# A change to a kernel

A Trainium2 kernel in raw Bass. Each change is traced through the code before it is run; then its result is given, and at the end why.

## The inputs

From the reference program:

~~~python
kernel_name = 'mk_macaron_d1_jaxref_r8_d0baf5'
~~~

The reference program's inputs, by name, type and shape:

~~~text
L0_attn_x: float32 [4, 1024, 128]
L0_attn_w_q12: float32 [128, 256]
L0_attn_w_k12: float32 [128, 256]
L0_attn_w_v: float32 [128, 128]
L0_attn_lambda_q1: float32 [128]
L0_attn_lambda_k1: float32 [128]
L0_attn_lambda_q2: float32 [128]
L0_attn_lambda_k2: float32 [128]
L0_ffn_Wr: float32 [8, 128]
L0_ffn_br: float32 [8]
L0_ffn_W1: float32 [8, 512, 128]
L0_ffn_b1: float32 [8, 512]
L0_ffn_W2: float32 [8, 128, 512]
L0_ffn_b2: float32 [8, 128]
L0_ffn_gamma: float32 [128]
L0_ffn_beta: float32 [128]
~~~

## The kernel

This version passes the check below. Parts that the changes do not touch are left out, as marked.

~~~python
import concourse.bass as bass
from concourse import mybir
from contextlib import ExitStack
F32 = mybir.dt.float32
F32R = mybir.dt.float32r
I32 = mybir.dt.int32
ALU = mybir.AluOpType
ACT = mybir.ActivationFunctionType
AX_X = mybir.AxisListType.X
PE, DVE = mybir.EngineType.PE, mybir.EngineType.DVE
P = 128
class Steps:
# ... lines 13 to 16 left out
    def then(self, ins):
        ins.then_inc(self.sem, 1)
        self.n += 1
        self.eng.wait_ge(self.sem, self.start + self.n)
def macaron_kernel(nc, x_in, w_q12, w_k12, w_v, lq1, lk1, lq2, lk2, Wr, br, W1, b1, W2, b2, gamma, beta, out):
    BATCHES, S, D = x_in.shape
    E, F, _ = W1.shape
    TB = S // P
    NT = BATCHES * TB
    N = BATCHES * S
    FC = F // P
    PAIRS = 2 * TB
# ... lines 29 to 34 left out
    SCALE = float(D) ** -0.25
# ... lines 36 to 43 left out
    with ctx:
        def sb(name, cols, dt=F32, parts=P):
            return ctx.enter_context(nc.sbuf_tensor(name, [parts, cols], dt))
        def sem(name):
            return ctx.enter_context(nc.semaphore(name))
        banks = ctx.enter_context(nc.psum_tensor("banks", [P, 8 * 512], F32))
        def bank(i, a=0, b=512):
# ... lines 51 to 56 left out
        biases = sb("biases", E * BIAS)
        gammab, betab = sb("gammab", D), sb("betab", D)
        brb = sb("brb", E)
        brt = sb("brt", E * TB)
        wrT = sb("wrT", E)
        wr = tgt[0:E, 0:D]
        b1r = tgt[0:E * FC, 6 * D:7 * D]
        qkw, wv = sb("qkw", 4 * D), sb("wv", D)
        ident, ones, upper = sb("ident", P), sb("ones", P), sb("upper", P)
# ... lines 66 to 72 stand in the diff
        G = E * TB
        lg, eq, oh1, oh2, cnt, pos, run = (sb(n, G) for n in ("lg", "eq", "oh1", "oh2", "cnt", "pos", "run"))
        first, segm = sb("first", G), sb("segm", G)
        m1, m2, kk, ex, den = (sb(n, TB) for n in ("m1", "m2", "kk", "ex", "den"))
        wts = sb("wts", NT * 2)
        slotf, slot = sb("slotf", 2 * TB), sb("slot", 2 * 2 * TB, I32)
        carry, base = sb("carry", E), sb("base", E)
        carry_i = sb("carry_i", E, I32)
        tile128 = sb("tile128", NT, parts=1)
        ntile, tend, onesE = sb("ntile", E, parts=1), sb("tend", E, parts=1), sb("onesE", E, parts=1)
        sidx = sb("sidx", SLOTS, parts=1)
        weights_at = sb("weights_at", SLOTS, I32, parts=1)
        biases_at = sb("biases_at", SLOTS, I32, parts=1)
        row_of = sb("row_of", SLOTS, I32, parts=1)
        padrows = sb("padrows", ROW)
        xh, xl = sb("xh", 2 * P, F32R), sb("xl", 2 * P, F32R)
        zb = sb("zb", PAIRS * D)
        xn = sb("xn", TB * D)
# ... lines 91 to 99 left out
            at[0] += n
            return scratch[:, at[0] - n:at[0]]
        xt, hs, hT, ys = lent(RING * ROW), lent(2 * F), lent(2 * F), lent(RING * D)
        cmp1, cmp2 = lent(E * NT)[0:1, :], lent(SLOTS * E)[0:1, :]
        eidf, offf, roff = (lent(SLOTS)[0:1, :] for _ in range(3))
        raw1, raw2 = scratch[:, 0:E * F], scratch[:, E * F:2 * E * F]
        mx, nb = sb("mx", 2 * TB), sb("nb", 2 * TB)
        l1, l2 = sb("l1", TB), sb("l2", TB)
        r1, r2, cc = sb("r1", TB), sb("r2", TB), sb("cc", TB)
# ... lines 109 to 122 stand in the diff
            "xl_ready", "h_ps", "h_sb", "hT_ps", "hT_sb", "y_ps", "y_sb", "z_used", "xn_ready",
            "xnT_ps", "xnT_sb", "proj_ps", "proj_act", "proj_dve", "v_ps", "v_sb",
            "s_ps", "nb_ready", "p_ready", "diff_ready", "dT_ps", "dT_sb", "oT_ps", "oT_sb", "o_ps",
            "values_added", "beta_added", "ss_ready", "so_ready", "x_done", "stored"))
        x_loaded = [sem(f"x_loaded{b}") for b in range(BATCHES)]
        xt_loaded = [sem(f"xt_loaded{r}") for r in range(RING)]
        rows_sent = [sem(f"rows_sent{par}") for par in range(2)]
        went_by = sem("went_by")
        z_loaded = [sem(f"z_loaded{h}") for h in range(2)]
        y_sent = [sem(f"y_sent{r}") for r in range(RING)]
        def cols(t, i, n):
            return t[:, i * n:(i + 1) * n] if isinstance(i, int) else t[:, bass.ds(i * n, n)]
        x_v = x_in.rearrange("b (p j) d -> b p (j d)", p=P)
        out_v = out.rearrange("b (p j) d -> b p (j d)", p=P)
# ... lines 137 to 143 stand in the diff
        xt_v = xt.rearrange("p (r c) -> p r c", r=RING)
        def by_expert(t):
            return t[:, :].rearrange("p (e t) -> p e t", e=E)
        def by_tile(t):
            return t[:, :].rearrange("p (e t) -> p t e", e=E)
        def over_experts(t):
            return t[:, :].unsqueeze(2).broadcast_to([P, TB, E])
        def over_tiles(t):
            return t[:, :].unsqueeze(2).broadcast_to([P, E, TB])
        def expert_offsets(eng, table, step, at, s, n):
            _, values = nc.values_load_multi_w_load_instructions(
# ... lines 155 to 161 stand in the diff
                eng.wait_ge(sem, v)
            eng.sem_inc(went_by, 1)
        block = ctx.enter_context(nc.Block())
        @block.sync
        def _(sp):
            for b in range(BATCHES):
                sp.dma_start(x[:, b * TB * D:(b + 1) * TB * D], x_v[b]).then_inc(x_loaded[b], 16)
            sp.dma_start(raw2.rearrange("d (e f) -> d e f", e=E), W2.rearrange("e d f -> d e f")).then_inc(w_loaded, 16)
            def experts(p):
                if p == 0:
                    sp.wait_ge(masks_made, 1)
# ... lines 173 to 178 left out
                for par in range(2):
                    sp.wait_ge(rows_sent[par], 16 * PAIRS * BATCHES // 2 * (p + 1))
# ... lines 181 to 214 left out
        def _(pool):
            steps = Steps(pool, pool_step)
# ... lines 217 to 219 left out
            pool.memset(nhalf[:, :], -0.5)
# ... lines 221 to 223 left out
            pool.iota(dest[:, :], [[2 * S, BATCHES], [2, TB], [1, 2]], base=0, channel_multiplier=2 * TB)
            pool.iota(base[:, :], [[REGION, E]], base=0, channel_multiplier=0, allow_small_or_imprecise_dtypes=True)
            pool.iota(first[:, :], [[-1, E], [0, TB]], base=E, channel_multiplier=0, allow_small_or_imprecise_dtypes=True)
            pool.iota(tile128[:, :], [[P, NT]], base=0, channel_multiplier=0, allow_small_or_imprecise_dtypes=True)
            steps.then(pool.iota(sidx[:, :], [[1, SLOTS]], base=0, channel_multiplier=0, allow_small_or_imprecise_dtypes=True))
            pool.affine_select(out=ident[:, :], in_=ident[:, :], compare_op=ALU.not_equal, fill=1.0, base=0,
                               pattern=[[-1, P]], channel_multiplier=1)
            pool.affine_select(out=upper[:, :], in_=upper[:, :], compare_op=ALU.is_gt, fill=0.0, base=0,
                               pattern=[[1, P]], channel_multiplier=-1)
            pool.iota(padrows[:, D:ROW].bitcast(I32), [[0, 1]], base=2 * N, channel_multiplier=1)
            steps.then(pool.affine_select(out=by_expert(segm), in_=by_expert(segm), compare_op=ALU.not_equal, fill=0.0, base=0,
                                          pattern=[[0, E], [1, TB]], channel_multiplier=0))
            pool.nop().then_inc(masks_made, 1)
# ... lines 237 to 243 stand in the diff
                    xb = x[:, b * TB * D:(b + 1) * TB * D].rearrange("p (j d) -> p j d", j=TB)
                    pool.tensor_tensor(xb, xb, betab[:, :].unsqueeze(1).broadcast_to([P, TB, D]), ALU.add).then_inc(beta_added, 1)
            def scatter(p, b, par, tiles=range(TB)):
                if tiles[0] == 0:
                    wait_apart(pool, (slots_ready, BATCHES * p + b + 1), (rows_copied, BATCHES * p + b + 1))
                for j in tiles:
                    for k in range(2):
                        pool.indirect_dma_start(rows, bass.IndirectOffsetOnAxis(slot_v[:, par, j, k:k + 1], 0),
                                                rowbuf_v[:, par, j, k, :], None).then_inc(rows_sent[par], 16)
            def experts(p):
                def send(lap, r):
                    wait_apart(pool, (y_sb, SLOTS * p + lap * RING + r + 1))
                    pool.indirect_dma_start(results, bass.IndirectOffsetOnAxis(xt_v[:, r, D:ROW].bitcast(I32), 0),
# ... lines 257 to 261 left out
            def value_scale(b, g):
                pool.wait_ge(ss_ready, GROUPS * b + g + 1)
                part = slice(g * QG, (g + 1) * QG)
                steps.then(pool.tensor_scalar(so[:, part], ss[:, part], OUT_GAIN / D, OUT_GAIN * EPS, ALU.mult, ALU.add))
                steps.then(pool.tensor_tensor(so[:, part], so[:, part], nhalf[:, 0:QG], ALU.pow))
                pool.tensor_tensor(so[:, part], so[:, part], r1[:, part], ALU.mult).then_inc(so_ready, 1)
# ... lines 268 to 292 left out
            scatter(1, BATCHES - 2, 0, range(TB // 2))
            value_scale(BATCHES - 1, 1)
            rstd(n)
            assert n == 4 * BATCHES - 1
            scatter(1, BATCHES - 2, 0, range(TB // 2, TB))
            scatter(1, BATCHES - 1, 1)
            add_beta(1)
            experts(1)
            for b in range(BATCHES):
# ... lines 302 to 309 stand in the diff
            for i, l in enumerate((lq1, lk1, lq2, lk2)):
                act.dma_start(lamv[:, i:i + 1], l.rearrange("(d a) -> d a", a=1)).then_inc(small_loaded, 16)
# ... lines 312 to 318 stand in the diff
                    act.wait_ge(wT_ps, 2 * g + 1)
# ... lines 320 to 325 stand in the diff
                act.activation(rowbuf_v[:, par, :, 1, 0:D], rb, ACT.Copy)
                act.activation(cols(tgt, b, TB * D).rearrange("p (j d) -> p j d", j=TB), rb, ACT.Copy).then_inc(rows_copied, 1)
            def copy_tgtT(a, i):
                act.wait_ge(tgtT_ps, 2 * a + i + 1)
                act.activation(tgtT[:, i * 512:(i + 1) * 512], bank(7), ACT.Copy).then_inc(tgtT_sb, 1)
            def gap(a):
                act.wait_ge(gap_ready, a + 1)
                act.activation(ex[:, :], ex[:, :], ACT.Exp).then_inc(gap_exp, 1)
            def experts(p):
# ... lines 335 to 364 left out
            def copy_v(b, i):
                act.wait_ge(v_ps, 2 * b + i + 1)
                act.activation(v[:, i * 512:(i + 1) * 512], bank(7), ACT.Copy).then_inc(v_sb, 1)
# ... lines 368 to 372 left out
                               banks[:, 4 * 512:6 * 512].rearrange("p (k q) -> p k q", k=TB), ACT.Copy).then_inc(dT_sb, 1)
            def o_copy(b, g):
                act.wait_ge(oT_ps, GROUPS * b + g + 1)
                act.activation(oT[:, :], bank(6), ACT.Copy).then_inc(oT_sb, 1)
            def squares(b, g):
                act.wait_ge(o_ps, GROUPS * b + g + 1)
                for q in range(QG):
                    i = g * QG + q
# ... lines 381 to 387 stand in the diff
                        act.wait_ge(nb_ready, 2 * t + m + 1)
                        if m == 0 and t >= 3:
                            act.wait_ge(dT_ps, t - 2)
                        if m == 1 and t >= 2:
                            act.wait_ge(diff_ready, t - 1)
                        act.activation(pp, banks[:, 2 * m * 512:(2 * m + 2) * 512], ACT.Exp,
                                       bias=nb[:, 2 * i + m:2 * i + m + 1], scale=SCALE,
                                       accum_out=ll[:, i:i + 1]).then_inc(p_ready, 1)
                last, after = b > 0, b < BATCHES - 1
                a = BATCHES + b - 1
                for i in range(TB):
                    probabilities(i)
                    if last and i == 0:
                        dT_copy(b - 1, TB - 1)
                    if last and i == 2:
                        o_copy(b - 1, 1)
                    if last and i == 3:
                        squares(b - 1, 1)
                    if i >= 2:
# ... lines 407 to 419 stand in the diff
                    copy_proj(b + 1)
# ... lines 421 to 446 stand in the diff
            def three(o, ah, al, bh, bl):
# ... lines 448 to 456 stand in the diff
                pe.wait_ge(w_loaded, 32)
                for g in experts:
                    if g >= 2:
                        pe.wait_ge(w1_sb, g - 1)
                        pe.wait_ge(w2_sb, g - 1)
                    for c in range(FC):
                        k = g * FC + c
                        ins = pe.transpose(bank(g % 2, c * P, (c + 1) * P), raw1[:, k * D:(k + 1) * D], ident[:, :])
                    ins.then_inc(wT_ps, 1)
                    for c in range(FC):
                        k = g * FC + c
                        ins = pe.transpose(bank(2 + g % 2, c * P, (c + 1) * P), raw2[:, k * P:(k + 1) * P], ident[:, :])
                    ins.then_inc(wT_ps, 1)
            def turn_rows(a, par, i):
                pe.wait_ge(rows_ready, a + 1)
                if i:
                    pe.wait_ge(tgtT_sb, 2 * a + 1)
                for j in range(4):
                    ins = pe.transpose(bank(7, j * P, (j + 1) * P), rowbuf_v[:, par, 4 * i + j, 0, 0:D], ident[:, :])
                ins.then_inc(tgtT_ps, 1)
            def logits(a):
                pe.wait_ge(tgtT_sb, 2 * a + 2)
                lo = bank(7, 0, G).rearrange("p (e t) -> p e t", e=E)
                for j in range(TB):
                    ins = pe.matmul(lo[:, :, j], tgtT[:, j * P:(j + 1) * P], wrT[:, :], start=True, stop=True)
                ins.then_inc(logits_ps, 1)
            def prefix(a):
                pe.wait_ge(cnt_ready, a + 1)
                pe.matmul(bank(7, 0, G), upper[:, :], cnt[:, :], start=True, stop=True)
                pe.matmul(bank(7, G, 2 * G), ones[:, :], cnt[:, :], start=True, stop=True).then_inc(prefix_ps, 1)
            def route(a, par):
                for i in range(2):
                    turn_rows(a, par, i)
                logits(a)
                prefix(a)
# ... lines 492 to 548 left out
            def turn_xn(b):
                pe.wait_ge(xn_ready, b + 1)
                if b:
                    pe.wait_ge(dT_sb, TB * b - 2)
                for t in range(TB):
                    ins = pe.transpose(bank(4 + t // 4, (t % 4) * P, (t % 4 + 1) * P), xn[:, t * D:(t + 1) * D], ident[:, :])
                ins.then_inc(xnT_ps, 1)
            def project(b):
                pe.wait_ge(xnT_sb, b + 1)
                for m in range(8):
# ... lines 559 to 561 left out
                    elif b:
                        pe.wait_ge(p_ready, 2 * TB * b - 1 + m // 2)
                    pe.matmul(bank(m % 4), qkw[:, (m // 2) * D:(m // 2 + 1) * D], xnT[:, h], start=True, stop=True).then_inc(proj_ps, 1)
            def project_v(b, i):
                if i:
                    pe.wait_ge(v_sb, 2 * b + 1)
# ... lines 568 to 587 left out
            def values(b, g, half):
                if half == 0:
                    pe.wait_ge(dT_sb, TB * b + (g + 1) * QG)
                    pe.wait_ge(v_sb, 2 * b + 2)
# ... lines 592 to 603 left out
            def attention(b):
                last, after = b > 0, b < BATCHES - 1
                a = BATCHES + b - 1
                pe.wait_ge(proj_act, 4 * b + 4)
                pe.wait_ge(proj_dve, 4 * b + 4)
                for i in range(TB):
                    scores(b, i)
                    if last and i == 0:
                        turn(b - 1, TB - 1)
                    if last and i in (1, 2):
                        values(b - 1, 1, i - 1)
                    if last and i == 3:
                        turn_back(b - 1, 1)
                        if b > 1:
                            pe.wait_ge(slots_ready, a)
                    if i >= 2:
                        turn(b, i - 2)
                    if i in (3, 4):
# ... lines 622 to 646 stand in the diff
                    weights(range((b - 1) * E // 2, b * E // 2))
            pe.wait_ge(lam_in, 1)
            pe.matmul(bank(5, 0, 2), ones[:, :], lamp[:, :], start=True, stop=True).then_inc(lam_ps, 1)
            pe.wait_ge(w1_sb, E)
            pe.wait_ge(w2_sb, E)
            pe.wait_ge(lam_exp, 1)
            pe.wait_ge(table_ready, 1)
            experts(0)
            turn_xn(0)
            project(0)
            for b in range(BATCHES):
                attention(b)
            turn(BATCHES - 1, TB - 1)
            for half in range(2):
                values(BATCHES - 1, 1, half)
            turn_back(BATCHES - 1, 1)
            pe.wait_ge(slots_ready, 2 * BATCHES - 1)
            route(2 * BATCHES - 1, 1)
            pe.wait_ge(table_ready, 2)
            experts(1)
# ... lines 667 to 678 stand in the diff
                dve.tensor_tensor(lamp[:, 1:2], lamv[:, 2:3], lamv[:, 3:4], ALU.mult).then_inc(lam_in, 1)
            def weights(experts):
                for g in experts:
                    dve.wait_ge(w_half, g + 1)
                    dve.tensor_tensor(w1l[:, g * F:(g + 1) * F], bank(g % 2), w1h[:, g * F:(g + 1) * F].bitcast(F32),
                                      ALU.subtract).then_inc(w1_sb, 1)
            def minus_lambda():
                dve.wait_ge(lam_exp, 1)
                steps.then(dve.tensor_tensor(nlam[:, :], lame[:, 1:2], lame[:, 0:1], ALU.subtract))
                steps.then(dve.tensor_scalar(nlam[:, :], nlam[:, :], -LAMBDA_INIT, None, ALU.add))
            def linked(ins):
                ins.then_inc(dve_step, 1)
                steps.n += 1
                wait_apart(dve, (dve_step, steps.start + steps.n))
            def tile_stats(st, src, tiles=range(TB)):
                for j in tiles:
                    ins = dve.bn_stats(st[:, j * 6:(j + 1) * 6], src(j))
                return ins
            def batch_stats(st, n):
# ... lines 698 to 708 stand in the diff
                return xn[:, j * D:(j + 1) * D]
            def x_stats(b, n):
                if n:
# ... lines 712 to 723 stand in the diff
            def choose(a):
                dve.wait_ge(lg_read, a + 1)
                for m, oh in ((m1, oh1), (m2, oh2)):
                    steps.then(dve.tensor_reduce(m[:, :], by_tile(lg), AX_X, ALU.max))
                    steps.then(dve.tensor_tensor(by_tile(eq), by_tile(lg), over_experts(m), ALU.is_equal))
                    steps.then(dve.tensor_tensor(eq[:, :], eq[:, :], first[:, :], ALU.mult))
                    steps.then(dve.tensor_reduce(kk[:, :], by_tile(eq), AX_X, ALU.max))
                    steps.then(dve.tensor_tensor(by_tile(oh), by_tile(eq), over_experts(kk), ALU.is_equal))
                    if oh is oh1:
                        steps.then(dve.scalar_tensor_tensor(lg[:, :], oh1[:, :], -3.0e38, lg[:, :], ALU.mult, ALU.add))
# ... lines 734 to 740 stand in the diff
                steps.then(dve.reciprocal(den[:, :], den[:, :]))
                dve.tensor_copy(w[:, :, 0], den[:, :])
                dve.tensor_tensor(w[:, :, 1], ex[:, :], den[:, :], ALU.mult)
                dve.wait_ge(prefix_ps, a + 1)
                steps.then(dve.tensor_tensor_scan(run[:, :], segm[:, :], bank(7, G, 2 * G), 0.0, ALU.mult, ALU.add))
                steps.then(dve.tensor_tensor(pos[:, :], run[:, :], bank(7, G, 2 * G), ALU.subtract))
                steps.then(dve.tensor_tensor(pos[:, :], pos[:, :], bank(7, 0, G), ALU.add))
                steps.then(dve.tensor_tensor(by_expert(pos), by_expert(pos), over_tiles(carry), ALU.add))
                steps.then(dve.tensor_tensor(carry[:, :], carry[:, :], by_expert(run)[:, :, TB - 1], ALU.add))
                sv = slotf[:, :].rearrange("p (t k) -> p t k", k=2)
                for k, oh in enumerate((oh1, oh2)):
# ... lines 752 to 759 stand in the diff
            def table():
                dve.tensor_copy(carry_i[:, :], carry[:, :])
                steps.then(dve.tensor_tensor(carry[:, :], carry[:, :], base[:, :], ALU.subtract))
                c1 = cmp1[:, :].rearrange("p (e t) -> p e t", e=E)
                steps.then(dve.tensor_tensor(c1, carry[0:1, :].unsqueeze(2).broadcast_to([1, E, NT]),
                                             tile128[:, :].unsqueeze(1).broadcast_to([1, E, NT]), ALU.is_gt))
                steps.then(dve.tensor_reduce(ntile[:, :], c1, AX_X, ALU.add))
                steps.then(dve.tensor_tensor_scan(tend[:, :], onesE[:, :], ntile[:, :], 0.0, ALU.mult, ALU.add))
                c2 = cmp2[:, :].rearrange("p (s e) -> p s e", e=E)
                steps.then(dve.tensor_tensor(c2, sidx[:, :].unsqueeze(2).broadcast_to([1, SLOTS, E]),
                                             tend[:, :].unsqueeze(1).broadcast_to([1, SLOTS, E]), ALU.is_ge))
                steps.then(dve.tensor_reduce(eidf[:, :], c2, AX_X, ALU.add))
                steps.then(dve.tensor_tensor(c2, c2, ntile[:, :].unsqueeze(1).broadcast_to([1, SLOTS, E]), ALU.mult))
                steps.then(dve.tensor_reduce(offf[:, :], c2, AX_X, ALU.add))
                steps.then(dve.tensor_tensor(offf[:, :], sidx[:, :], offf[:, :], ALU.subtract))
                steps.then(dve.tensor_scalar(offf[:, :], offf[:, :], float(P), None, ALU.mult))
                steps.then(dve.scalar_tensor_tensor(roff[:, :], eidf[:, :], float(REGION), offf[:, :], ALU.mult, ALU.add))
                dve.tensor_scalar(row_of[:, :], roff[:, :], float(E * REGION), None, ALU.min)
                dve.tensor_scalar(weights_at[:, :], eidf[:, :], float(E - 1), float(F), ALU.min, ALU.mult)
                steps.then(dve.tensor_scalar(biases_at[:, :], eidf[:, :], float(E - 1), float(BIAS), ALU.min, ALU.mult))
                dve.tensor_copy(carry[:, :], base[:, :]).then_inc(table_ready, 1)
            def experts(p):
                def later(s, n):
                    return p > 0 or not isinstance(s, int) or s >= n
                def x_rest(s, u):
                    g, k = SLOTS * p + s, u % 2
                    dve.wait_ge(xh_ready, g + 1)
                    dve.tensor_tensor(xl[:, k * P:(k + 1) * P], bank(k, 0, P), xh[:, k * P:(k + 1) * P].bitcast(F32),
                                      ALU.subtract).then_inc(xl_ready, 1)
                def relu(s, u):
# ... lines 790 to 793 left out
                    for c in range(FC):
                        ins = dve.tensor_scalar(hT[:, k * F + c * P:k * F + (c + 1) * P], bank(4 + k, c * P, (c + 1) * P),
                                                biases[:, c:][:, bass.ds(b_at[u], 1)], 0.0, ALU.add, ALU.max)
                    ins.then_inc(hT_sb, 1)
                def add_b2(s, u):
# ... lines 799 to 803 left out
                    dve.tensor_tensor(ys[:, r * D:(r + 1) * D], bank(6 + k, 0, D), biases[:, FC:][:, bass.ds(b_at[u], D)], ALU.add).then_inc(y_sb, 1)
# ... lines 805 to 825 left out
            def merge_tiles(p, b, tiles):
                h = tiles[0] * 2 // TB
                dve.wait_ge(z_loaded[h], 16 * (BATCHES * p + b + 1))
                def w(j, k):
                    c = (b * TB + j) * 2 + k
                    return wts[:, c:c + 1]
                for j in tiles:
                    c = (b * TB + j) * D
                    ins = dve.scalar_tensor_tensor(xn_tile(j), zb[:, 2 * j * D:(2 * j + 1) * D], w(j, 0), tgt[:, c:c + D], ALU.mult, ALU.add)
                steps.then(ins)
                for j in tiles:
                    ins = dve.scalar_tensor_tensor(xn_tile(j), zb[:, (2 * j + 1) * D:(2 * j + 2) * D], w(j, 1), xn_tile(j), ALU.mult, ALU.add)
                if (tiles[-1] + 1) * 2 % TB == 0:
                    ins.then_inc(z_used, 1)
                    dve.wait_ge(z_used, 2 * (BATCHES * p + b) + h + 1)
                else:
                    steps.then(ins)
                return tile_stats(st_r, xn_tile, tiles)
            def merge_center(n):
                dve.wait_ge(ln_stats, n + 1)
                for j in range(TB):
                    ins = dve.scalar_tensor_tensor(xn_tile(j), xn_tile(j), mv[n % 2][:, j, 0:1], gammab[:, :], ALU.subtract, ALU.mult)
                steps.then(ins)
            def merge_add(p, b, n):
                dve.wait_ge(ln_rstd, n + 1)
                dve.wait_ge(beta_added, BATCHES * p + b + 1)
                for j in range(TB):
                    xj = x_tile(b)(j)
                    ins = dve.scalar_tensor_tensor(xj, xn_tile(j), rs[n % 2][:, j:j + 1], xj, ALU.mult, ALU.add)
                if p:
                    ins.then_inc(x_done, 1)
                    dve.wait_ge(x_done, b + 1)
                else:
                    steps.then(ins)
            def merge(p, b, n):
                for h in range(2):
                    ins = merge_tiles(p, b, range(h * TB // 2, (h + 1) * TB // 2))
                linked(ins)
# ... lines 864 to 871 stand in the diff
                    dve.tensor_copy(qk[:, m * 512:(m + 1) * 512], bank(m % 4)).then_inc(proj_dve, 1)
            def add_values(b, g):
                dve.wait_ge(so_ready, GROUPS * b + g + 1)
                for q in range(QG):
                    i = g * QG + q
                    xi = x_tile(b)(i)
                    ins = dve.scalar_tensor_tensor(xi, bank(6, q * P, (q + 1) * P), so[:, i:i + 1], xi, ALU.mult, ALU.add)
                ins.then_inc(values_added, 1)
                dve.wait_ge(values_added, GROUPS * b + g + 1)
            def attention(b, n):
                def maxima(i):
                    for m in range(2):
# ... lines 884 to 886 left out
                        dve.tensor_scalar(nb[:, c], mx[:, c], -SCALE, None, ALU.mult).then_inc(nb_ready, 1)
                def difference(i):
                    c = slice(i, i + 1)
                    dve.wait_ge(p_ready, 2 * (TB * b + i) + 2)
                    dve.reciprocal(r1[:, c], l1[:, c])
                    steps.then(dve.reciprocal(r2[:, c], l2[:, c]))
                    steps.then(dve.tensor_scalar(cc[:, c], l1[:, c], r2[:, c], nlam[:, 0:1], ALU.mult, ALU.mult))
                    pp = p1[(TB * b + i) % 3]
                    dve.scalar_tensor_tensor(pp, p2[i % 2], cc[:, c], pp, ALU.mult, ALU.add).then_inc(diff_ready, 1)
                last, after = b > 0, b < BATCHES - 1
                a = BATCHES + b - 1
                for i in range(TB):
# ... lines 899 to 925 stand in the diff
                    choose(a)
                if after:
                    copy_proj(b + 1, (1, 3))
                difference(TB - 1)
                if after:
                    copy_proj(b + 1, (5, 7))
                add_values(b, 0)
                if last:
                    place(a, b - 1)
                return n
# ... lines 936 to 944 stand in the diff
                if 0 < b < 3:
                    weights(range((b - 1) * E // 2, b * E // 2))
            minus_lambda()
            table()
            experts(0)
# ... lines 950 to 963 stand in the diff
                merge(1, b, n + 1 + b)
_INS = ['L0_attn_x', 'L0_attn_w_q12', 'L0_attn_w_k12', 'L0_attn_w_v', 'L0_attn_lambda_q1', 'L0_attn_lambda_k1',
        'L0_attn_lambda_q2', 'L0_attn_lambda_k2', 'L0_ffn_Wr', 'L0_ffn_br', 'L0_ffn_W1', 'L0_ffn_b1', 'L0_ffn_W2',
        'L0_ffn_b2', 'L0_ffn_gamma', 'L0_ffn_beta']
_OUTS = [((4, 1024, 128), 'float32')]
def kernel(**inputs):
    import numpy as _np
    import concourse.bacc as _bacc
# ... lines 972 to 985 left out
~~~

## The check

Each version is built for the chip and then run in the instruction-level simulator with its race detector on. The run must end, and the outputs must be finite and agree with the reference within bounds. A version can fail by a data race, a semaphore race, a deadlock, NaN or inf, wrong values, a read of memory that it has not written, or a refusal by the build. The simulator fills memory that was never written with NaN and refuses most reads of bytes that still belong to an earlier tile. The race detector takes semaphore waits and drains, with what follows from them, as order. Queue order serves between TensorE's matmuls and transposes, except in the row-tile case below; on another engine it does not order a compute instruction's write after an earlier compute instruction's read, whatever the distance. It also counts as data races, when nothing orders them, two engines on one PSUM bank and 32-partition quadrant, reads included; two matmuls from different row tiles of one tiling mode into one bank and quadrant; and two Pool instructions in which different Q7 cores both read or both write the same 16 partitions, the cores being counted from each operand's start partition. A wait on an engine's compute instruction covers its earlier compute instructions. Most reads of SBUF or PSUM bytes last written under another tensor's name are refused, padding included.

## Change 1, to the kernel above

~~~diff
--- before.py
+++ after.py
@@ -66,7 +66,7 @@
         lamv, lamp, lame, nlam = sb("lamv", 4), sb("lamp", 2), sb("lame", 2), sb("nlam", 1)
         nhalf = sb("nhalf", TB)
         st_x, st_r = sb("st_x", TB * 6), sb("st_r", TB * 6)
-        mv2, rs2 = sb("mv", 2 * TB * 2), sb("rs", 2 * TB)
+        mv2, rs2, nm2 = sb("mv", 2 * TB * 2), sb("rs", 2 * TB), sb("nm", 2 * TB)
         rowbuf = sb("rowbuf", 2 * TB * 2 * ROW)
         dest = sb("dest", NT * 2, I32)
         tgtT = sb("tgtT", TB * P)
@@ -109,14 +109,14 @@
         oT = sb("oT", QG * P)
         sq = oT
         ss, so = sb("ss", TB), sb("so", TB)
-        (w_loaded, small_loaded, masks_made, pool_step, dve_step, wT_ps, w_half, w1_sb, w2_sb, wr_ps,
+        (router_loaded, router_ready, w_loaded, small_loaded, masks_made, pool_step, dve_step, wT_ps, w_half, w1_sb, w2_sb, wr_ps,
          lam_in, lam_ps, lam_exp, ln_stats, ln_rstd, rows_ready, rows_copied, tgtT_ps, tgtT_sb, logits_ps, lg_read,
          gap_ready, gap_exp, cnt_ready, prefix_ps, slots_ready, table_ready, pads_sent,
          xT_ps, xh_ready, xl_ready, h_ps, h_sb, hT_ps, hT_sb, y_ps, y_sb,
          z_used, xn_ready, xnT_ps, xnT_sb, proj_ps, proj_act, proj_dve,
          v_ps, v_sb, s_ps, nb_ready, p_ready, diff_ready, dT_ps, dT_sb, oT_ps, oT_sb, o_ps, values_added, beta_added,
          ss_ready, so_ready, x_done, stored) = (sem(n) for n in (
-            "w_loaded", "small_loaded", "masks_made", "pool_step", "dve_step", "wT_ps", "w_half",
+            "router_loaded", "router_ready", "w_loaded", "small_loaded", "masks_made", "pool_step", "dve_step", "wT_ps", "w_half",
             "w1_sb", "w2_sb", "wr_ps", "lam_in", "lam_ps", "lam_exp", "ln_stats", "ln_rstd", "rows_ready",
             "rows_copied", "tgtT_ps", "tgtT_sb", "logits_ps", "lg_read", "gap_ready", "gap_exp", "cnt_ready",
             "prefix_ps", "slots_ready", "table_ready", "pads_sent", "xT_ps", "xh_ready",
@@ -137,7 +137,7 @@
         results_v = results.rearrange("(b p j) d -> b p (j d)", p=P, b=BATCHES)
         rowbuf_v = rowbuf[:, :].rearrange("p (a j k r) -> p a j k r", a=2, j=TB, k=2)
         mv = [mv2[:, i * 2 * TB:(i + 1) * 2 * TB].rearrange("p (j c) -> p j c", c=2) for i in range(2)]
-        rs = [rs2[:, i * TB:(i + 1) * TB] for i in range(2)]
+        rs, nm = ([t[:, i * TB:(i + 1) * TB] for i in range(2)] for t in (rs2, nm2))
         bias_v = biases[:, :].rearrange("p (e c) -> p e c", e=E)
         dest_v = dest[:, :].rearrange("p (t k) -> p t k", k=2)
         slot_v = slot[:, :].rearrange("p (a j k) -> p a j k", a=2, k=2)
@@ -155,7 +155,7 @@
                 table[0:1, s:s + n] if isinstance(s, int) else table[0:1, bass.ds(s, n)], engines=[eng], min_val=0, max_val=(E - 1) * step,
                 skip_runtime_bounds_check_because="VectorE clamps the table to the last expert")
             return {at + i: value for i, value in enumerate(values)}
-        N_SMALL = 13
+        N_SMALL = 10
         GROUPS = TB // QG
         def wait_apart(eng, *waits):
             for sem, v in waits:
@@ -237,7 +237,9 @@
             def rstd(n):
                 wait_apart(pool, (ln_stats, n + 1))
                 steps.then(pool.tensor_scalar(rs[n % 2], mv[n % 2][:, :, 1], EPS, 0.0, ALU.add, ALU.add))
-                pool.tensor_tensor(rs[n % 2], rs[n % 2], nhalf[:, :], ALU.pow).then_inc(ln_rstd, 1)
+                steps.then(pool.tensor_tensor(rs[n % 2], rs[n % 2], nhalf[:, :], ALU.pow))
+                steps.then(pool.tensor_tensor(nm[n % 2], mv[n % 2][:, :, 0], rs[n % 2], ALU.mult))
+                pool.tensor_scalar(nm[n % 2], nm[n % 2], -1.0, 0.0, ALU.mult, ALU.add).then_inc(ln_rstd, 1)
             def add_beta(p):
                 pool.wait_ge(rows_ready, BATCHES * (p + 1))
                 for b in range(BATCHES):
@@ -302,8 +304,9 @@
                 rstd(4 * BATCHES + b)
         @block.scalar
         def _(act):
-            act.dma_start(wr[:, :], Wr).then_inc(small_loaded, 16)
-            act.dma_start(brb[:, :], br.partition_broadcast(P)).then_inc(small_loaded, 16)
+            act.dma_start(wr[:, :], Wr).then_inc(router_loaded, 16)
+            act.dma_start(b1r, b1.rearrange("e (c f) -> (e c) f", f=P)).then_inc(router_loaded, 16)
+            act.dma_start(brb[:, :], br.partition_broadcast(P)).then_inc(router_loaded, 16)
             act.dma_start(qkw[:, 0:2 * D], w_q12).then_inc(small_loaded, 16)
             act.dma_start(qkw[:, 2 * D:4 * D], w_k12).then_inc(small_loaded, 16)
             act.dma_start(wv[:, :], w_v).then_inc(small_loaded, 16)
@@ -312,7 +315,6 @@
             act.dma_start(gammab[:, :], gamma.partition_broadcast(P)).then_inc(small_loaded, 16)
             act.dma_start(betab[:, :], beta.partition_broadcast(P)).then_inc(small_loaded, 16)
             act.dma_start(bias_v[:, :, FC:BIAS], b2.partition_broadcast(P)).then_inc(small_loaded, 16)
-            act.dma_start(b1r, b1.rearrange("e (c f) -> (e c) f", f=P)).then_inc(small_loaded, 16)
             act.dma_start(raw1.rearrange("f (g d) -> f g d", d=D), W1.rearrange("e (c f) d -> f (e c) d", f=P)).then_inc(w_loaded, 16)
             def weights(experts):
                 for g in experts:
@@ -320,6 +322,19 @@
                     act.activation(w1h[:, g * F:(g + 1) * F], bank(g % 2), ACT.Copy).then_inc(w_half, 1)
                     act.wait_ge(wT_ps, 2 * g + 2)
                     act.activation(w2T[:, g * F:(g + 1) * F], bank(2 + g % 2), ACT.Copy).then_inc(w2_sb, 1)
+            def normalise(dst, b, n):
+                act.wait_ge(ln_rstd, n + 1)
+                for j in range(TB):
+                    c = (b * TB + j) * D
+                    ins = act.activation(dst(j), x[:, c:c + D], ACT.Identity, scale=rs[n % 2][:, j:j + 1], bias=nm[n % 2][:, j:j + 1])
+                return ins
+            def make_rows(p, b, n):
+                par, sent = b % 2, BATCHES // 2 * p + b // 2
+                if sent:
+                    act.wait_ge(rows_sent[par], 16 * PAIRS * sent)
+                normalise(lambda j: rowbuf_v[:, par, j, 0, 0:D], b, n).then_inc(rows_ready, 1)
+            def make_xn(b, n):
+                normalise(lambda j: xn[:, j * D:(j + 1) * D], b, n).then_inc(xn_ready, 1)
             def copy_rows(p, b, par):
                 act.wait_ge(rows_ready, BATCHES * p + b + 1)
                 rb = rowbuf_v[:, par, :, 0, 0:D]
@@ -381,7 +396,7 @@
                     ins = act.activation(sq[:, q * D:(q + 1) * D], bank(6, q * P, (q + 1) * P), ACT.Square,
                                          scale=r1[:, i:i + 1], accum_out=ss[:, i:i + 1])
                 ins.then_inc(ss_ready, 1)
-            def attention(b):
+            def attention(b, n):
                 def probabilities(i):
                     t = TB * b + i
                     for m, (pp, ll) in enumerate(((p1[t % 3], l1), (p2[t % 2], l2))):
@@ -407,13 +422,17 @@
                         dT_copy(b, i - 2)
                     if i in (3, 4):
                         copy_v(b, i - 3)
+                    if last and i == 5:
+                        make_rows(1, b - 1, n + after)
+                    if after and i == 6:
+                        make_xn(b + 1, n + after + last)
+                    if last and i == 6:
+                        copy_tgtT(a, 0)
+                if last:
+                    copy_tgtT(a, 1)
                 o_copy(b, 0)
-                if last:
-                    copy_tgtT(a, 0)
                 if after:
                     copy_xnT(b + 1)
-                if last:
-                    copy_tgtT(a, 1)
                 squares(b, 0)
                 dT_copy(b, TB - 2)
                 if after:
@@ -421,26 +440,32 @@
                 if last:
                     gap(a)
                     copy_rows(1, b - 1, (b - 1) % 2)
-            def route(p, b, par):
+                return n + 2 * after + last
+            def route(p, b, par, n):
+                make_rows(p, b, n)
                 copy_rows(p, b, par)
                 for i in range(2):
                     copy_tgtT(BATCHES * p + b, i)
                 gap(BATCHES * p + b)
-            for b in range(BATCHES):
-                route(0, b, b % 2)
+            act.wait_ge(wr_ps, 1)
+            for b in range(BATCHES):
+                route(0, b, b % 2, b)
                 if 0 < b < 3:
                     weights(range((b - 1) * E // 2, b * E // 2))
             act.wait_ge(lam_ps, 1)
             act.activation(lame[:, :], bank(5, 0, 2), ACT.Exp).then_inc(lam_exp, 1)
             experts(0)
+            n = BATCHES + 1
+            make_xn(0, n)
             copy_xnT(0)
             copy_proj(0)
-            for b in range(BATCHES):
-                attention(b)
+            n += 1
+            for b in range(BATCHES):
+                n = attention(b, n)
             dT_copy(BATCHES - 1, TB - 1)
             o_copy(BATCHES - 1, 1)
             squares(BATCHES - 1, 1)
-            route(1, BATCHES - 1, 1)
+            route(1, BATCHES - 1, 1, n)
             experts(1)
         @block.tensor
         def _(pe):
@@ -448,9 +473,9 @@
                 pe.matmul(o, ah, bh, start=True, stop=False)
                 pe.matmul(o, ah, bl, start=False, stop=False)
                 return pe.matmul(o, al, bh, start=False, stop=True)
-            def small_weights():
+            def router_weights():
                 pe.wait_ge(masks_made, 1)
-                pe.wait_ge(small_loaded, 16 * N_SMALL)
+                pe.wait_ge(router_loaded, 48)
                 pe.transpose(bank(4, 0, E), wr[:, :], ident[0:E, 0:E])
                 pe.transpose(bank(4, E, E + E * FC), b1r, ident[0:E * FC, 0:E * FC]).then_inc(wr_ps, 1)
             def weights(experts):
@@ -622,25 +647,24 @@
                         project_v(b, i - 3)
                     if i in (6, 7):
                         values(b, 0, i - 6)
+                    if last and i in (6, 7):
+                        pe.wait_ge(v_sb, 2 * b + 2)
+                        turn_rows(a, (b - 1) % 2, i - 6)
                 if last:
-                    pe.wait_ge(v_sb, 2 * b + 2)
-                    turn_rows(a, (b - 1) % 2, 0)
+                    logits(a)
                 if after:
                     turn_xn(b + 1)
-                if last:
-                    turn_rows(a, (b - 1) % 2, 1)
                 turn_back(b, 0)
                 if after:
                     pe.wait_ge(xnT_sb, b + 2)
                 turn(b, TB - 2)
-                if last:
-                    logits(a)
                 if after:
                     project(b + 1)
                 if last:
                     pe.wait_ge(lg_read, a + 1)
                     prefix(a)
-            small_weights()
+            router_weights()
+            pe.wait_ge(router_ready, 1)
             for b in range(BATCHES):
                 route(b, b % 2)
                 if 0 < b < 3:
@@ -667,12 +691,15 @@
         @block.vector
         def _(dve):
             steps = Steps(dve, dve_step)
-            def small_weights():
+            def router_weights():
                 dve.wait_ge(wr_ps, 1)
                 dve.tensor_copy(wrT[:, :], bank(4, 0, E))
                 dve.tensor_copy(bias_v[:, :, 0:FC], bank(4, E, E + E * FC).rearrange("p (e c) -> p e c", e=E))
                 dve.tensor_copy(by_expert(brt), over_tiles(brb))
-                dve.tensor_copy(carry[:, :], base[:, :])
+                dve.tensor_copy(carry[:, :], base[:, :]).then_inc(router_ready, 1)
+                dve.wait_ge(router_ready, 1)
+            def small_weights():
+                dve.wait_ge(small_loaded, 16 * N_SMALL)
                 dve.tensor_scalar(gammab[:, :], gammab[:, :], 0.5, None, ALU.mult)
                 dve.tensor_scalar(betab[:, :], betab[:, :], 0.5, None, ALU.mult)
                 dve.tensor_tensor(lamp[:, 0:1], lamv[:, 0:1], lamv[:, 1:2], ALU.mult)
@@ -698,11 +725,6 @@
                 for j in range(TB):
                     ins = dve.bn_aggr(mv[n % 2][:, j, :], st[:, j * 6:(j + 1) * 6])
                 ins.then_inc(ln_stats, 1)
-            def normalise(dst, src, n):
-                dve.wait_ge(ln_rstd, n + 1)
-                for j in range(TB):
-                    ins = dve.tensor_scalar(dst(j), src(j), mv[n % 2][:, j, 0:1], rs[n % 2][:, j:j + 1], ALU.subtract, ALU.mult)
-                return ins
             def x_tile(b):
                 return lambda j: x[:, (b * TB + j) * D:(b * TB + j + 1) * D]
             def xn_tile(j):
@@ -712,12 +734,6 @@
                     dve.wait_ge(ln_stats, n)
                 linked(tile_stats(st_x, x_tile(b)))
                 batch_stats(st_x, n)
-            def make_rows(p, b, n):
-                par, sent = b % 2, BATCHES // 2 * p + b // 2
-                if sent:
-                    dve.wait_ge(rows_sent[par], 16 * PAIRS * sent)
-                normalise(lambda j: rowbuf_v[:, par, j, 0, 0:D], x_tile(b), n)
-                dve.tensor_copy(rowbuf_v[:, par, :, :, D].bitcast(I32), dest_v[:, b * TB:(b + 1) * TB, :]).then_inc(rows_ready, 1)
             def read_logits(a):
                 dve.wait_ge(logits_ps, a + 1)
                 dve.tensor_tensor(lg[:, :], bank(7, 0, G), brt[:, :], ALU.add).then_inc(lg_read, 1)
@@ -734,7 +750,10 @@
                 dve.tensor_tensor(cnt[:, :], oh1[:, :], oh2[:, :], ALU.add).then_inc(cnt_ready, 1)
                 dve.tensor_tensor(ex[:, :], m2[:, :], m1[:, :], ALU.subtract).then_inc(gap_ready, 1)
             def place(a, b):
-                par = b % 2
+                par, sent = b % 2, a // 2
+                if sent:
+                    dve.wait_ge(rows_sent[par], 16 * PAIRS * sent)
+                dve.tensor_copy(rowbuf_v[:, par, :, :, D].bitcast(I32), dest_v[:, b * TB:(b + 1) * TB, :])
                 dve.wait_ge(gap_exp, a + 1)
                 steps.then(dve.tensor_scalar(den[:, :], ex[:, :], 1.0, None, ALU.add))
                 w = wts[:, b * 2 * TB:(b + 1) * 2 * TB].rearrange("p (t k) -> p t k", k=2)
@@ -752,8 +771,7 @@
                     steps.then(dve.tensor_tensor(eq[:, :], oh[:, :], pos[:, :], ALU.mult))
                     steps.then(dve.tensor_reduce(sv[:, :, k], by_tile(eq), AX_X, ALU.add))
                 dve.tensor_copy(slot[:, par * 2 * TB:(par + 1) * 2 * TB], slotf[:, :]).then_inc(slots_ready, 1)
-            def route(p, b, n):
-                make_rows(p, b, n)
+            def route(p, b):
                 read_logits(BATCHES * p + b)
                 choose(BATCHES * p + b)
                 place(BATCHES * p + b, b)
@@ -864,8 +882,6 @@
                 batch_stats(st_r, n)
                 merge_center(n)
                 merge_add(p, b, n)
-            def make_xn(b, n):
-                normalise(xn_tile, x_tile(b), n).then_inc(xn_ready, 1)
             def copy_proj(b, ms):
                 for m in ms:
                     dve.wait_ge(proj_ps, 8 * b + m + 1)
@@ -899,27 +915,22 @@
                     maxima(i)
                     if i:
                         difference(i - 1)
-                    if after and i in (0, 1):
-                        merge_tiles(0, b + 1, range(2 * i, 2 * i + 2))
+                    if after and i == 0:
+                        merge_tiles(0, b + 1, range(TB // 2))
+                    if after and i == 1:
+                        linked(merge_tiles(0, b + 1, range(TB // 2, TB)))
+                        batch_stats(st_r, n)
                     if after and i == 2:
-                        linked(merge_tiles(0, b + 1, range(4, TB)))
-                        batch_stats(st_r, n)
+                        merge_center(n)
                     if after and i == 3:
-                        merge_center(n)
+                        merge_add(0, b + 1, n)
+                        n += 1
                     if last and i == 4:
                         add_values(b - 1, 1)
-                    if after and i == 4:
-                        merge_add(0, b + 1, n)
+                        x_stats(b - 1, n)
                         n += 1
-                    if last and i == 5:
-                        x_stats(b - 1, n)
                     if after and i == 5:
-                        x_stats(b + 1, n + last)
-                    if last and i == 6:
-                        make_rows(1, b - 1, n)
-                        n += 1
-                    if after and i == 6:
-                        make_xn(b + 1, n)
+                        x_stats(b + 1, n)
                         n += 1
                 if last:
                     read_logits(a)
@@ -936,9 +947,11 @@
             for b in range(2):
                 dve.wait_ge(x_loaded[b], 16)
                 x_stats(b, b)
-            small_weights()
-            for b in range(BATCHES):
-                route(0, b, b)
+            router_weights()
+            for b in range(BATCHES):
+                route(0, b)
+                if b == 0:
+                    small_weights()
                 if b < 2:
                     dve.wait_ge(x_loaded[b + 2], 16)
                     x_stats(b + 2, b + 2)
@@ -950,14 +963,13 @@
             n = BATCHES
             merge(0, 0, n)
             x_stats(0, n + 1)
-            make_xn(0, n + 1)
             copy_proj(0, (1, 3, 5, 7))
             n += 2
             for b in range(BATCHES):
                 n = attention(b, n)
             add_values(BATCHES - 1, 1)
             x_stats(BATCHES - 1, n)
-            route(1, BATCHES - 1, n)
+            route(1, BATCHES - 1)
             table()
             experts(1)
             for b in range(BATCHES):
~~~

### Trace

1. Hunks in order.
- `nm2`: new SBUF, 2*TB fp32 columns.
- Semaphores: `router_loaded`, `router_ready`.
- `nm` views; `N_SMALL` 13 to 10.
- Pool `rstd`: `pow` followed by two ops making `nm = -mean*rs`.
- ACT DMAs: `wr`, `b1r`, `brb` on `router_loaded`.
- ACT: `normalise`, `make_rows`, `make_xn` move here from DVE; `rows_ready` and `xn_ready` are now ACT increments.
- ACT `attention(b, n)`: row and xn work at i=5 and 6, `copy_tgtT` earlier.
- ACT main: `wait_ge(wr_ps, 1)`, count `n`.
- PE: `router_weights` waits 48; turn_rows/logits (bank 7) earlier; `router_ready` wait.
- DVE: `router_weights`/`small_weights` split; `normalise`, `make_rows` and `make_xn` removed; index copy moved into `place`; merge steps earlier; `small_weights` after route 0.

2. DMA counts. `router_loaded` gets three DMAs, 48, which PE awaits in full. `small_loaded` keeps q12, k12, v, four lambdas, gamma, beta, b2: 10, matching `16 * N_SMALL`. PE no longer waits on it, yet reads `qkw` and `wv`. DVE waits for 160 and then increments `lam_in`, and PE has `pe.wait_ge(lam_in, 1)` before `project`. Covered.

3. `wr` and `b1r` lie in `tgt`, which ACT `copy_rows` overwrites. `act.wait_ge(wr_ps, 1)` orders the PE reads first. `brb` is read by DVE after `wr_ps`, itself after 48. DVE writes columns 0:FC of each expert in `bias_v` while the b2 DMA may write FC:BIAS: disjoint bytes.

4. Does Pool read `betab` before DVE scales it, now that `rows_ready` is ACT's? `add_beta(0)` needs `rows_ready` 4. ACT's fourth `make_rows` needs `ln_rstd` 4, from `ln_stats` 4, from `x_stats(3, 3)`, which DVE issues after `small_weights`. Ordered.

5. Statistics indices, BATCHES=4. ACT starts at n=5 with `make_xn(0, 5)`; DVE has `x_stats(0, n + 1)` with n=4, so 5. attention(0, 6): merge 6, xn 7 on both sides, return 8. attention(1, 8): merge 8, rows 9, xn 10, return 11. attention(2, 11): 11, 12, 13, return 14. attention(3, 14): rows 14, return 15. Final rows 15 on both; the closing merges use 16 to 19, as Pool's `rstd(4 * BATCHES + b)`. They agree.

6. Can Pool rewrite `rs[n%2]`/`nm[n%2]` while ACT still reads index n-2? n=2: DVE issues `x_stats(2)` after `read_logits(0)`, which waits for logits built from ACT's rows 0. n=7: after `copy_proj(0)`, which waits on projections built from ACT's `make_xn(0, 5)`. n=11 follows `read_logits(4)`, after rows 9. n=15 follows projections of xn 13. The even merge indices wait on `ln_rstd` in DVE. All closed, and the same chains cover Pool's reads of `mv`.

7. Operands: ACT takes `[P,1]` scale and bias pointers with SBUF input and output, legal by the Trainium skill's ScalarE page. Pool touches SBUF only, and its dependent ops are separated by `steps.then`. In `place`, `a // 2` equals the old `BATCHES // 2 * p + b // 2`: a=6 gives 3 both ways. The index column precedes `slots_ready` on DVE, which scatter awaits.

8. `rows_ready` formerly came from DVE. What else hung on that? PE `turn_rows` has `pe.wait_ge(rows_ready, a + 1)` and then transposes into all of bank 7. The previous bank-7 readers are in DVE `place(a-1)`: the scan over `bank(7, G, 2 * G)`, the subtraction of it, and the add of `bank(7, 0, G)`. In the old code, DVE issued `make_rows(0, 1)` after `place(0, 0)`, with `steps.then` waits after each bank read, so `rows_ready` 2 proved those reads done.

9. Follow the new code for b=0 to 1. PE: `prefix(0)` waits `cnt_ready` 1, writes bank 7, increments `prefix_ps`, then goes straight to `turn_rows(1, 1, 0)`, which waits only for `rows_ready` 2. ACT: `gap(0)` waits `gap_ready` 1, increments `gap_exp`, then `make_rows(0, 1, 1)`. There b//2 = 0, so no `rows_sent` wait; it needs `ln_rstd` 2 and increments `rows_ready` to 2. DVE meanwhile sits in `place(0, 0)`: `gap_exp`, den, reciprocal, `prefix_ps`, then the bank-7 reads. ACT passes nothing that follows those reads except, possibly, `ln_rstd` 2.

10. Where does `ln_rstd` 2 come from? DVE makes `ln_stats` 2 by `x_stats(1, 1)` before `router_weights`, well before `place(0, 0)`. Pool's `rstd(1)` needs only that. The Pool lines placing `rstd(1)` against `scatter(0, 0)` are left out; only if the scatter, with its `slots_ready` 1 wait, came first would the chain close. The printed waits of ACT and PE supply no edge. The early statistics of two batches suit `rstd(1)` running ahead, but that order is not printed.

11. Other edges for this pair: `turn_rows` with i=0 has no `tgtT_sb` wait. The `slots_ready` wait occurs in PE only in `attention` with `b > 1` and before the final route, not in this loop. `weights` runs on PE only after b=1 and b=2, so its `w1_sb` waits cannot serve 0 to 1. PE writing bank 7 while DVE reads it is a collision by the Trainium skill's PSUM page, on bank and quadrant, and the transposes also destroy the prefix counts.

12. Remaining places. In attention, ACT i=5 needs DVE's i=4 `x_stats(b - 1)`, and ACT i=6 needs DVE's i=5; DVE needs only earlier `p_ready` values there: no cycle. PE at i=6 and 7 turns rows after `v_sb`, and `tgtT_sb` alternates with ACT's `copy_tgtT`. ACT writes `xn` after `ln_rstd` that follows DVE's `merge_add`; the next merge writes `xn` after `proj_ps`, hence after PE's transposes. Merge halves keep `z_used` increments at tiles 3 and 7. For attention's bank 7, `slots_ready` a at i=3 covers the preceding `place`.

13. Weighing: counts, indices and buffer reuse hold. One edge was lost: PE's rewrite of bank 7 for row set 1 against DVE's reads in `place(0, 0)`. It is unordered unless unseen Pool order happens to tie `ln_rstd` 2 to `slots_ready` 1. The forecast is a data race on bank 7, met in the first routing loop.

Verdict before the run: it fails with a data race (chance of passing: 20 in 100).

### Result

The version failed with a data race.

~~~text
PsumBankConflict: PSUM bank conflict (core 0): PE WRITE(banks) and the earlier DVE READ(banks) both use PSUM bank 7, partitions 0-31, and nothing orders them: the earlier instruction is DVE instruction #58 and engine PE is only synchronized with DVE instructions through #50.
Prior Instruction I-5372 : DVE TensorTensor wait:S[dve_step]>=17 out=[dt.float32@pos_set:[[64, 128], [1, 64]]] in=[dt.float32@pos_set:[[64, 128], [1, 64]], dt.float32@banks_set+3584:[[4096, 128], [1, 64]]] op=AluOpType.add  update:S[dve_step]++1
Current Instruction I-2576 :  PE Matmult wait:S[rows_ready]>=2 out=[dt.float32@banks_set+3584:[[4096, 128], [1, 128]]] in=[dt.float32@ident_set:[[128, 128], [1, 128]], dt.float32@rowbuf_set+2064:[[4128, 128], [1, 128]]] start_tensor_calc=True stop_tensor_calc=True is_transpose=True tile_size=(128, 128) tile_position=(0, 0) 
~~~

## Trying a fix

Steps 8 to 11 found this: DVE instruction #58 is the add of `bank(7, 0, G)` in `place(0, 0)`; I-2576 is the first transpose of `turn_rows(1, 1, 0)`, held only by `rows_ready` 2. PE's `route` must wait for `slots_ready` a; attention and the last route already do.

~~~diff
--- before.py
+++ after.py
@@ -511,4 +511,6 @@
                 pe.matmul(bank(7, G, 2 * G), ones[:, :], cnt[:, :], start=True, stop=True).then_inc(prefix_ps, 1)
             def route(a, par):
+                if a:
+                    pe.wait_ge(slots_ready, a)
                 for i in range(2):
                     turn_rows(a, par, i)
~~~

Each `place` raises `slots_ready` once, after its waited bank reads, so count a covers `place(a - 1)`, which needs nothing from the next rows' transposes: no cycle. The final route repeats a wait already met. The count, index and buffer chains hold in the printed lines. The main risk is a second fault behind the first, perhaps in the left-out Pool order of `rstd` and scatters, met by the earlier attention steps. Chance of passing: 83 in 100.

The patched version passed the check.

The run confirms that the added wait orders this pair and that no second fault shows; the patched version was not run on a chip. It cures the fault. The wait covers all of `place(a - 1)`, as the old order did, so it gives up an overlap with the slot arithmetic after the bank reads. "attention and the last route already do" is too wide: attention waits only under `if b > 1:`.

## Why change 1 failed

Before the change, DVE itself raised `rows_ready` for the next rows, after the whole of the preceding `place`, so the wait in `turn_rows` covered that engine's bank reads too. Raised by ACT, it proves only ACT's own earlier work and what ACT's waits cover.

The deciding rule is in the check and in the Trainium skill's PSUM page: two engines may not use one bank and quadrant unordered. That page reports a hardware error with wrong read data for an actual overlap, so a chip is exposed too (not run).

The trace in hindsight. The forecast was right, for the right cause. Steps 8 and 9 decided it. Step 12 has false words, "DVE needs only earlier `p_ready` values there": at i=4 DVE also waits for `so_ready` in `add_values`, through ACT's `squares` at i=3, and at i=3 for `ln_rstd` and `beta_added` in `merge_add`. No cycle follows from those. Its `slots_ready` wait at i=3 exists only for b above 1; for b=1, `table_ready` 1 covers `place(3, 3)`. Step 6 says "All closed" but lists only some indices; n=12 over the xn use of n=10, for one, is not listed, and is closed by `copy_proj(2, ...)`. Step 10 left Pool's order open because its lines are left out; the result settles that no such order connects the pair. The patched version passed with a wait on `slots_ready` in PE's `route`.

To carry over. When a semaphore's increment moves to another engine, list what its waits proved beyond the data it names, such as the old engine having finished reading a PSUM bank that the waiter overwrites.
